# A change to a kernel

A Trainium2 kernel in raw Bass. Each change is traced through the code before it is run; then its result is given, and at the end why.

## The inputs

From the reference program:

~~~python
kernel_name = 'mk_gnn_preln_d4_gnn_r32_772ee2'
~~~

The reference program's inputs, by name, type and shape:

~~~text
x: float32 [3125, 96]
src: int32 [53125]
dst: int32 [53125]
edge_attr_4: float32 [53125, 4]
L0_gnn_W_in: float32 [96, 96]
L0_gnn_b_in: float32 [96]
L0_gnn_gcn_W: float32 [3, 96, 96]
L0_gnn_gcn_b: float32 [3, 96]
L0_gnn_W_out: float32 [96, 96]
L0_gnn_b_out: float32 [96]
L1_gnn_W_node: float32 [96, 96]
L1_gnn_b_node: float32 [96]
L1_gnn_g_node: float32 [96]
L1_gnn_beta_node: float32 [96]
L1_gnn_W_edge: float32 [4, 96]
L1_gnn_b_edge: float32 [96]
L1_gnn_g_edge: float32 [96]
L1_gnn_beta_edge: float32 [96]
L1_gnn_W_msg: float32 [288, 96]
L1_gnn_b_msg: float32 [96]
L1_gnn_g_msg: float32 [96]
L1_gnn_beta_msg: float32 [96]
L2_gnn_W: float32 [96, 96]
L2_gnn_att_src: float32 [96]
L2_gnn_att_dst: float32 [96]
L2_gnn_bias: float32 [96]
L3_gnn_Wl: float32 [96, 96]
L3_gnn_bl: float32 [96]
L3_gnn_Wr: float32 [96, 96]
L3_gnn_gamma: float32 [96]
L3_gnn_beta: float32 [96]
~~~

## The kernel

This version passes the check below. Parts that the changes do not touch are left out, as marked.

~~~python
import concourse.bass as bass
import numpy as np
from concourse import mybir
from contextlib import ExitStack
DT = mybir.dt
ALU = mybir.AluOpType
ACT = mybir.ActivationFunctionType
AX = mybir.AxisListType
N, E, D, DE = 3125, 53125, 96, 4
# ... lines 10 to 27 stand in the diff
LN_EPS = 1e-5
BN_EPS = 1e-5
LOGIT_BOUND = 40.0
# ... lines 31 to 33 left out
def build_program(nc, x, dst_tiles, src_tiles, dst_lanes, dst_runs, src_runs, edge_attr_T, weights_T,
                  weights_msg_edge, edge_W, edge_cols, bias_rows, out):
    fp32, fp16, bf16, i32, i16, u32 = DT.float32, DT.float16, DT.bfloat16, DT.int32, DT.int16, DT.uint32
    ctx = ExitStack()
    with ctx:
        def sb(name, shape, dt):
            return ctx.enter_context(nc.sbuf_tensor(name, shape, dt))
        def sem(name):
            return ctx.enter_context(nc.semaphore(name))
        def carver(region):
            at = [0]
            def take(lanes, words):
                piece = region[0:lanes, at[0]:at[0] + words]
                at[0] += words
                assert at[0] <= region.shape[1], at[0]
                return piece
            return take
        P_dram = nc.dram_tensor("src_part", [N, D], fp32).ap()
        Q_dram = nc.dram_tensor("dst_part", [N, D], fp32).ap()
        F_dram = nc.dram_tensor("dst_part_at_first_edge", [E, D], fp32).ap()
        S_dram = nc.dram_tensor("running_sums", [E, D], fp32).ap()
        F_runs = F_dram.rearrange("(p j) c -> p j c", p=P)
        S_runs = S_dram.rearrange("(p j) c -> p j c", p=P)
        CT = sb("counts_T", [P, B, NPAD], fp16)
        CT_words = CT[:, :, :].rearrange("p b n -> p (b n)").bitcast(fp32)
        NWORDS = B * NPAD // 2
# ... lines 60 to 72 stand in the diff
        upto_pos = sb("edges_upto", [P, 2, B], fp32)
        dinv = sb("dinv", [P, B], fp32)
        lnm = sb("lnm", [P, B], fp32)
        lnv = sb("lnv", [P, B], fp32)
        row_of = sb("row_of", [P, 2, B], i32)
        bn_rows = sb("bn_rows", [P, 2, D], fp32)
# ... lines 79 to 85 stand in the diff
        cols = take(RR, 3 * RC).rearrange("p (r c) -> p r c", r=3)
        e_dst = take(RR, RC * P).bitcast(i32)
        e_src = take(RR, RC * P).bitcast(i32)
        f_q, f_r = take(RR, RC * P), take(RR, RC * P)
        sel = take(RR, RC * S // 2).bitcast(fp16).rearrange("p (c s) -> p c s", c=RC)
        sel_a = take(RR, S // 2).bitcast(fp16)
        tq = take(RR, 4 * RC * P // 2 ).bitcast(fp16).rearrange("p (q c i) -> p q c i", q=4, c=RC)
# ... lines 93 to 104 stand in the diff
        run_ring = take(P, 2 * T).bitcast(i32).rearrange("p (r t) -> p r t", r=2)
# ... lines 106 to 117 stand in the diff
        RE = take(D, 2 * G * P).rearrange("p (s w) -> p s w", s=2)
        squares = take(P, G * P)
        SO, Dr = (take(P, 2 * G * D).rearrange("p (s k c) -> p s k c", s=2, k=G) for _ in range(2))
        same = take(P, T)
# ... lines 122 to 135 left out
        take = carver(AR)
        HS = take(P, B * (D + 1)).rearrange("p (b c) -> p b c", b=B)
# ... lines 138 to 150 left out
        H = AR[0:P, 0:2400].rearrange("p (b c) -> p b c", c=D)
        SPL = AR[0:P, 2400:4800].bitcast(fp16).rearrange("p (s b c) -> p s b c", s=2, c=D)
        take = carver(AR[:, 4800:6000])
        top_spread = take(P, P)
# ... lines 155 to 160 stand in the diff
        PS = ctx.enter_context(nc.psum_tensor("PS", [128, 4096], fp32))
        PT = [PS[:, 1024 * k:1024 * k + 640].rearrange("p (k c) -> p k c", c=128) for k in range(2)]
        PO = [PS[:, 2048 + 1024 * k:2048 + 1024 * k + 640].rearrange("p (k c) -> p k c", c=128) for k in range(2)]
# ... lines 164 to 170 stand in the diff
        att_w = sem("att_w")
        ends_ready, ends_psum = sem("ends_ready"), sem("ends_psum")
        att_added, att_bounded = sem("att_added"), sem("att_bounded")
        max_step, acc_T, diag_ready, row_psum = (
            sem("max_step"), sem("acc_T"), sem("diag_ready"), sem("row_psum"))
        att_cols, bend_done, exp_done, w_done, att_psum = (
# ... lines 177 to 185 stand in the diff
        ld_d = [sem(f"ld_d{k}") for k in range(2)]
        st_s = [sem(f"st_s{k}") for k in range(2)]
        rows_here = [sem(f"rows_here{k}") for k in range(4)]
        pq_ready, p_stored, q_stored, q_first, d_scattered = (
            sem("pq_ready"), sem("p_stored"), sem("q_stored"), sem("q_first"), sem("d_scattered"))
        pre_psum, pre_relu, src_in, z_ready, q_step, s_step, y_done, sq_done, sq_summed, rpart_psum = (
            sem("pre_psum"), sem("pre_relu"), sem("src_in"), sem("z_ready"), sem("q_step"), sem("s_step"), sem("y_done"),
# ... lines 193 to 195 left out
        def reach(eng, s, v):
            if not isinstance(v, int) or v > 0:
                eng.wait_ge(s, v)
# ... lines 199 to 208 left out
        def before(it, c, end=NCH):
            return not isinstance(it, int) or 4 * it + c < end
        def src_blocks(eng, body, last=True):
            for i in range(5):
                body(i, i)
            with eng.Fori(0, (B - 5) // 10 - (not last)) as it:
                for j in range(5, 15):
                    body(it * 10 + j, j % 10)
            if not last:
# ... lines 218 to 232 stand in the diff
        split_ready, agg_psum, agg_sbuf = sem("split_ready"), sem("agg_psum"), sem("agg_sbuf")
        var_ready, std_ready = sem("var_ready"), sem("std_ready")
        y_ready, bn_sum = sem("y_ready"), sem("bn_sum")
        tb_ones = sem("tb_ones")
        out_ready, stored = sem("out_ready"), sem("stored")
        block = ctx.enter_context(nc.Block())
        @block.sync
        def _(sp):
# ... lines 241 to 246 left out
            for k in range(8):
                sp.dma_start(WT[0:D, k, :], weights_T[k]).then_inc(ld_w, 16)
            sp.dma_start(WT[D:D + 1, :, :], bias_rows[0:8].rearrange("(o k) c -> o k c", o=1)).then_inc(ld_w, 16)
            sp.wait_ge(runs_below, 1)
            sp.dma_start(X[:, :, :], x.rearrange("(b p) c -> p b c", p=P)).then_inc(ld_x, 16)
            for k, row in enumerate((11, 12, 13, 4)):
# ... lines 253 to 267 stand in the diff
            sp.dma_start(WT[D:D + 1, 0:3, :], bias_rows[8:11].rearrange("(o k) c -> o k c", o=1)).then_inc(ld_w, 16)
            for k in range(4):
                sp.dma_start(ROWS[:, k, :], bias_rows[14 + k:15 + k, :].to_broadcast([P, D])).then_inc(ld_p, 16)
# ... lines 271 to 275 left out
            def load_idx(it, c):
                slot, used = ring(it, c, 4)
# ... lines 278 to 286 left out
            def load_attr_and_dst(it, c):
                slot, i = c % 2, it * 4 + c
# ... lines 289 to 315 left out
            for k in range(2):
                sp.dma_start(ROWS[:, k, :], bias_rows[21 + k:22 + k, :].to_broadcast([P, D])).then_inc(ld_p, 16)
            for g in range(NG):
                sp.wait_ge(out_ready, g + 1)
                sp.dma_start(out.rearrange("(b p) c -> p b c", p=P)[:, G * g:G * g + G, :], X[:, G * g:G * g + G, :]
                             ).then_inc(stored, 16)
# ... lines 322 to 328 stand in the diff
                      allow_small_or_imprecise_dtypes=True).then_inc(pool_consts, 1)
# ... lines 330 to 344 stand in the diff
                    if n >= 2:
                        pool.wait_ge(runs_counted, n - 1)
                    pool.indirect_dma_start(out=run_ring[:, n % 2, :], out_offset=None, in_=dst_runs,
# ... lines 348 to 354 stand in the diff
                                        ).then_inc(d_scattered, 16)
            pool.wait_ge(q_stored, 16)
            pool.wait_ge(q_step, 1)
            pool.indirect_dma_start(out=QB[:, 0, 0, :], out_offset=None, in_=Q_dram,
                                    in_offset=bass.IndirectOffsetOnAxis(ap=dst_first[:, :].bitcast(u32), axis=0)).then_inc(q_first, 16)
# ... lines 360 to 389 left out
        def _(dve):
            chain = [0]
            def link(ins):
                chain[0] += 1
                ins.then_inc(dve_chain, 1)
                dve.wait_ge(dve_chain, chain[0])
            def floor_div(out, in_, d):
                link(dve.tensor_scalar(out, in_, 1.0 / d, 0.5 / d - 0.5, ALU.mult, ALU.add))
                link(dve.tensor_scalar(out, out, ROUND, ROUND, ALU.add, ALU.subtract))
            r_w0, r_w1, r_d, r_z, r_cum, r_o, r_next, r_v = (rows[:, k, :] for k in range(8))
            dve.wait_ge(ld_rows, 32)
            floor_div(r_w0, rows_i[:, 0, :], W)
            floor_div(r_w1, rows_i[:, 1, :], W)
# ... lines 403 to 409 stand in the diff
            link(dve.tensor_copy(r_next[:, 0:T - 1], r_o[:, 1:T]))
            dve.tensor_tensor(r_v, r_w0, r_o, ALU.subtract).then_inc(step_rows, 1)
            dve.wait_ge(ld_edges, 48)
            floor_div(f_q, e_src, P)
# ... lines 414 to 434 left out
            HALF = S // 2
            dve.wait_ge(step_tables, 1)
            for h in range(2):
                s = slice(h * HALF, (h + 1) * HALF)
                ps = [PS[0:P, (4 * h + q) * 512:(4 * h + q) * 512 + HALF] for q in range(4)]
                link(dve.tensor_copy(keyL[:, s], ps[0]))
# ... lines 441 to 487 stand in the diff
            def over_blocks(v, nb=B):
                return v.unsqueeze(2).to_broadcast([P, nb, D])
            def over_nodes(v, nb=B):
                return v.to_broadcast([P, nb, D])
            def rsqrt(v):
                n_chain[0] += 1
                dve.wait_ge(std_ready, n_chain[0])
                link(dve.reciprocal(v, v))
# ... lines 496 to 539 left out
            def split(scale, scaled_first):
                reach(dve, agg_psum, len(PB) * n_split[0])
                n_split[0] += 1
                for k in range(len(PB)):
# ... lines 544 to 546 left out
                    dve.scalar_tensor_tensor(SPL[:, 1, bl, :], v, scale, SPL[:, 0, bl, :], ALU.mult, ALU.subtract
                                             ).then_inc(split_ready, 1)
            def summed_products(use):
                for k in range(len(PB)):
                    bl, nb = blocks_of(k)
                    dve.wait_ge(prod_psum, n_prod[0] + 1)
# ... lines 553 to 576 stand in the diff
            layer_norm()
            def to_h(bl, ps, g):
# ... lines 579 to 583 left out
            for l in range(3):
# ... lines 585 to 588 left out
                def conv(k, bl, nb, ps):
# ... lines 590 to 593 left out
                    if k == len(PB) - 1 and l == 2:
                        ins.then_inc(h_ready, 1)
                    else:
                        link(ins)
# ... lines 598 to 609 stand in the diff
            n_bn = [0]
            def sum_nodes(v, row):
                dve.tensor_reduce(row, v.rearrange("p b c -> p c b"), AX.X, ALU.add).then_inc(y_ready, 1)
                n_bn[0] += 1
                dve.wait_ge(bn_sum, n_bn[0])
            def batch_norm(v, square, gamma, beta, use, then=None):
                mean, scale = bn_rows[:, 0:1, :], bn_rows[:, 1:2, :]
# ... lines 617 to 861 left out
            batch_norm(H, Y, ROWS[:, 0:1, :], ROWS[:, 1:2, :],
                       use=lambda bl: dve.scalar_tensor_tensor(X[:, bl, :], H[:, bl, :], 0.0, X[:, bl, :], ALU.max, ALU.add
                                                               ).then_inc(out_ready, 1))
# ... lines 865 to 871 stand in the diff
                                     start=True, stop=True)
            last.then_inc(step_cols, 1)
            pe.wait_ge(tile_tables, 1)
            HALF = S // 2
            for h in range(2):
                for q in range(4):
                    for c in range(RC):
                        last = pe.matmul(PS[0:P, (4 * h + q) * 512:(4 * h + q) * 512 + HALF], tq[:, q, c, :],
                                         sel[:, c, h * HALF:(h + 1) * HALF], start=(c == 0), stop=(c == RC - 1))
            last.then_inc(step_tables, 1)
            pe.wait_ge(runs_below, 1)
            pe.wait_ge(step_tables_used, 1)
            for q in range(2):
                for b in range(B):
# ... lines 886 to 913 stand in the diff
                pe.wait_ge(prod_used, n_prod[0]) if n_prod[0] else None
                for g in range(NG):
# ... lines 916 to 920 left out
                    for k in range(G):
                        last = pe.transpose(PT[n_t[0] % 2][0:D, k, 0:P], H[:, g * G + k, :], ident[:, :])
# ... lines 923 to 925 left out
            def products(w, rows_in, more=None):
                for g in range(NG):
                    if n_prod[0] >= 2:
                        pe.wait_ge(prod_used, n_prod[0] - 1)
                    for k in range(G):
                        n0 = (g * G + k) * P
                        last = pe.matmul(PO[n_prod[0] % 2][0:P, k, 0:D], TB[0:rows_in, n0:n0 + P], WT[0:rows_in, w, :],
                                         start=True, stop=True)
                        if more is not None:
# ... lines 935 to 941 stand in the diff
                    n0, nn = PB[k]
                    for s in range(2):
                        last = pe.matmul(PS[0:D, 512 * (k % 4):512 * (k % 4) + nn],
                                         SPL[:, s, b, :] if isinstance(b, int) else SPL[:, s, bass.ds(b, 1), :].rearrange("p o c -> p (o c)"),
                                         CT[:, b, n0:n0 + nn] if isinstance(b, int) else CT[:, bass.ds(b, 1), n0:n0 + nn].rearrange("p o n -> p (o n)"),
                                         start=first and s == 0, stop=final and s == 1)
                    return last
                def product(k):
                    n0, nn = PB[k]
                    pe.wait_ge(agg_sbuf, done + k + 1)
                    reach(pe, prod_used, n_prod[0] - 1)
                    for c in range(nn // P):
                        last = pe.matmul(PO[n_prod[0] % 2][0:P, c, 0:D], TB[0:D, n0 + c * P:n0 + (c + 1) * P], WT[0:D, w, :],
                                         start=True, stop=True)
                    last.then_inc(prod_psum, 1)
# ... lines 957 to 981 stand in the diff
            for l in range(3):
                pe.wait_ge(top_ready, l + 1)
# ... lines 984 to 992 stand in the diff
            products(6, D)
            products(5, D + 1)
# ... lines 995 to 1002 left out
            def pre(it, c):
# ... lines 1004 to 1006 left out
                for k in range(G):
                    last = pe.matmul(psE[:, k, :], eW[:, :], ea[:, slot, k * P:(k + 1) * P], start=True, stop=True)
                last.then_inc(pre_psum, 1)
            def edge_step(it, c):
# ... lines 1011 to 1013 left out
                for k in range(G):
                    last = pe.matmul(psR[c % 2][:, k, :], RE[:, c % 2, k * P:(k + 1) * P], W3[:, :], start=True, stop=True)
# ... lines 1016 to 1024 left out
            for g in range(NG):
# ... lines 1026 to 1028 left out
                for k in range(G):
                    last = pe.matmul(PO[n_prod[0] % 2][0:P, k, 0:D], tail_hot[g * G + k], SO[:, 0, G - 1, :], start=True, stop=True)
# ... lines 1031 to 1054 left out
            for k, (n0, nn) in enumerate(DST):
                nc_ = nn // P
                reach(pe, ox_ready, k - 1)
                def weighted(i, slot):
# ... lines 1059 to 1064 left out
                    for c in range(nc_):
                        last = pe.matmul(PSO[k % 2][:, c, 0:D + 1], att[:, slot % 5, c * P:(c + 1) * P],
# ... lines 1067 to 1071 left out
                for c in range(nc_):
                    last = pe.matmul(PSO[k % 2][:, c, 0:D + 1], att[:, (B - 1) % 5, c * P:(c + 1) * P], HS[:, B - 1, :],
# ... lines 1074 to 1080 left out
        def _(act):
            n_t, n_prod, n_agg, n_var = [0], [0], [0], [0]
            def root(v):
                n_var[0] += 1
                act.wait_ge(var_ready, n_var[0])
                act.activation(v, v, ACT.Sqrt).then_inc(std_ready, 1)
            def transposes():
                if n_prod[0]:
                    act.wait_ge(prod_psum, n_prod[0])
                for g in range(NG):
                    act.wait_ge(hT_psum, n_t[0] + 1)
                    act.activation(TB[0:D, g * G * P:(g + 1) * G * P].rearrange("p (k n) -> p k n", k=G),
                                   PT[n_t[0] % 2][0:D, :, 0:P], ACT.Copy).then_inc(hT_sbuf, 1)
# ... lines 1094 to 1164 stand in the diff
            root(lnv[:, :])
            transposes()
# ... lines 1167 to 1230 left out
    zeros = np.zeros(D, np.float32)
# ... lines 1232 to 1234 left out
    rows = [i["L0_gnn_b_in"], zeros, zeros, zeros, i["L0_gnn_b_out"], i["L1_gnn_b_node"], zeros, i["L1_gnn_b_msg"],
            zeros, i["L3_gnn_bl"], zeros, *i[gcn + "b"],
            *(i["L1_gnn_" + k] for k in ("g_node", "beta_node", "g_msg", "beta_msg")),
            *(i["L2_gnn_" + k] for k in ("att_src", "att_dst", "bias")), i["L3_gnn_gamma"], i["L3_gnn_beta"]]
# ... lines 1239 to 1255 left out
~~~

## The check

Each version is built for the chip and then run in the instruction-level simulator with its race detector on. The run must end, and the outputs must be finite and agree with the reference within bounds. A version can fail by a data race, a semaphore race, a deadlock, NaN or inf, wrong values, a read of memory that it has not written, or a refusal by the build. The simulator fills memory that was never written with NaN and refuses most reads of bytes that still belong to an earlier tile.

## Change 1, to the kernel above

~~~diff
--- before.py
+++ after.py
@@ -10,18 +10,22 @@
 P = 125
 B = N // P
 T = E // P
-W = 10
+W = 20
 NWIN = -(-N // W)
-NPAD = NWIN * W
+NPAD = N + 1
 U = 8
 S = -(-(T + NWIN - 1) // U) * U
-RING = 4
-AHEAD = 3
-SPAD = S + AHEAD
+SLOTS = 6
+HOTS = 6
+PER_WAIT = 4
 RC, RR = 5, T // 5
 ROUND = 12582912.0
 G = 5
 NG = B // G
+ST = 500
+NST = -(-E // ST)
+UNITS = 3 * 7 * B
+STAT_AT = {i * UNITS // NST: i for i in range(NST)}
 PB = [(b * 500, min(500, N - b * 500)) for b in range(7)]
 DST = PB[-1:] + PB[:-1]
 NCH = T // G
@@ -60,13 +64,11 @@
         CT_own = [CT[:, :, :].rearrange("p b n -> p (b n)")[:, 0:(B - 1) * (NPAD + P)].rearrange("p (b w) -> p b w", b=B - 1)[:, :, 0:P],
                   CT[:, B - 1:B, (B - 1) * P:B * P]]
         SETUP = 12600
-        POOL_ZEROS, DVE_ZEROS = 5600, 4400
         X = sb("X", [P, B, D], fp32)
         AR = sb("arena", [128, 9125], fp32)
         ident = sb("ident", [P, P], fp32)
         identb = sb("identb", [P, P], bf16)
         ones = sb("ones", [P, P], fp32)
-        iota_w = sb("iota_w", [P, B * W], i16)
         WT = sb("weights", [D + 1, 8, D], fp32)
         ROWS = sb("node_row_params", [P, 4, D], fp32)
         node_id = sb("node_id", [P, B], fp32)
@@ -79,7 +81,7 @@
         W3 = sb("W3", [D, D], fp32)
         eW = sb("eW", [DE + 1, D], fp32)
         ecols = sb("ecols", [D, 6], fp32)
-        tcol = iota_w[0:D, :].bitcast(fp32)[:, 0:D + 1]
+        esum = sb("esum", [D, 2, NST], fp32)
         take = carver(CT_words[:, NWORDS - SETUP:NWORDS])
         rows = take(1, 8 * T).rearrange("p (r t) -> p r t", r=8)
         rows_i = take(1, 2 * T).bitcast(i32).rearrange("p (r t) -> p r t", r=2)
@@ -93,12 +95,13 @@
         wrow = take(P, S)
         trow = take(P, S)
         take = carver(AR)
-        keyL = take(P, SPAD)
-        keyR = take(P, SPAD)
+        keyL = take(P, S)
+        keyR = take(P, S)
         onehotL = take(P, U * 64).bitcast(bf16).rearrange("p (r k) -> p r k", r=U)[:, :, 0:P]
-        dist = take(P, U * 64).bitcast(bf16).rearrange("p (r k) -> p r k", r=U)[:, :, 0:P]
-        onehotR = take(P, 4 * B * W // 2).bitcast(fp16).rearrange("p (r k) -> p r k", r=4)
-        win_addr = take(1, S).bitcast(i32)
+        onehotR = take(P, U * B * W // 2).bitcast(fp16).rearrange("p (r k) -> p r k", r=U)
+        slot_at = take(1, S).bitcast(i32)
+        slot_wait = take(1, S // PER_WAIT).bitcast(i32)
+        steps_upto = take(1, 2 * P).bitcast(i32)
         iota_s = take(P, S // 2).bitcast(i16)
         below_words = take(P, 3126)
         below = below_words.bitcast(bf16).rearrange("p (q n) -> p q n", q=2)
@@ -106,12 +109,11 @@
         node_edge, counted = take(P, 2 * B), take(P, 2 * B)
         run_last = take(P, 1).bitcast(i32)
         ones_b = take(P, 1).bitcast(bf16)[:, 0:1]
-        zeros = take(P, G * D)
-        esum = take(D, 2 * NCH).rearrange("p (q i) -> p q i", q=2)
-        take = carver(below_words)
-        attr = take(DE + 1, G * P)
-        feat = take(D, G * P)
-        feat_sq = take(D, G * P)
+        zeros = below_words[:, 0:G * D]
+        wlast, wdiv = below_words[0:1, 0:S], below_words[0:1, S:2 * S]
+        wsign = [below_words[0:P, 2 * S:3 * S], below_words[0:P, 4 * S:5 * S]]
+        iota_w = below_words[:, 3 * S:3 * S + B * W // 2].bitcast(i16)
+        upto_col = counted[:, 2 * B - 2:2 * B]
         iota_n = X[:, :, :].rearrange("p b c -> p (b c)").bitcast(i16)[:, 0:3126]
         take = carver(AR)
         ea = take(DE + 1, 2 * G * P).rearrange("p (s w) -> p s w", s=2)
@@ -155,6 +157,9 @@
         maxima = take(P, len(PB))
         top, half_scale, unscale = take(P, 1), take(P, 1), take(P, 1)
         dinv_unscaled = take(P, B)
+        spare = take(P, 2 * ST)
+        attr = spare[0:DE + 1, :].rearrange("p (s w) -> p s w", s=2)
+        tcol = spare[0:D, 0:D + 1]
         Y = AR[0:P, 2400:4800].rearrange("p (b c) -> p b c", c=D)
         TB = AR[0:D + 1, 6000:9125]
         TMP = [AR[0:P, 6000 + n0:6000 + n0 + nn // P * D].rearrange("p (b c) -> p b c", c=D) for n0, nn in PB]
@@ -164,7 +169,8 @@
         psR = [PS[0:P, 1024 * k:1024 * k + 640].rearrange("p (k c) -> p k c", c=128)[:, :, 0:D] for k in (1, 2)]
         psE = PT[0][0:D, :, 0:P]
         msg_sq = PS[0:P, 3072:3072 + G * D]
-        psF = PS[0:D, 2048:2688].rearrange("p (k c) -> p k c", c=128)[:, :, 0:P]
+        psF = [PS[0:D, 512 * k:512 * k + ST] for k in (5, 7)]
+        slots = [PS[0:P, 512 * k:512 * k + B * W] for k in range(SLOTS)]
         PSA = PS[0:P, 1024:1536].rearrange("p (c n) -> p c n", c=4)
         att_rows = [[PS[0:P, 512 * (3 + 2 * k + r):512 * (3 + 2 * k + r) + 512] for r in range(2)] for k in range(2)]
         PSO = [PS[0:P, 512 * k:512 * k + 512].rearrange("p (c n) -> p c n", c=4) for k in range(2)]
@@ -177,9 +183,11 @@
             sem("att_cols"), sem("bend_done"), sem("exp_done"), sem("w_done"), sem("att_psum"))
         turns = sem("turns")
         ox_ready, tanh_done = sem("ox_ready"), sem("tanh_done")
-        d_zero, zeros_set = sem("d_zero"), sem("zeros_set")
-        attr_ones, ld_attr, sq_read, sq_total = sem("attr_ones"), sem("ld_attr"), sem("sq_read"), sem("sq_total")
-        ea_ones, stat_pre, feat_free, stat_sums = sem("ea_ones"), sem("stat_pre"), sem("feat_free"), sem("stat_sums")
+        d_zero = [sem(f"d_zero{k}") for k in range(5)]
+        zeros_set = sem("zeros_set")
+        attr_ones, sq_read, sq_total = sem("attr_ones"), sem("sq_read"), sem("sq_total")
+        ld_attr = [sem(f"ld_attr{k}") for k in range(2)]
+        ea_ones, stat_pre, feat_here, stat_sums = sem("ea_ones"), sem("stat_pre"), sem("feat_here"), sem("stat_sums")
         edge_shift, edge_const, edge_const_psum, ld_e = sem("edge_shift"), sem("edge_const"), sem("edge_const_psum"), sem("ld_e")
         ld_ea = [sem(f"ld_ea{k}") for k in range(2)]
         ld_idx = [sem(f"ld_idx{k}") for k in range(4)]
@@ -218,15 +226,15 @@
                 for i in range(B - 10, B - 1):
                     body(i, i % 10)
         ld_edges, ld_rows, ld_w, ld_x, ld_p = sem("ld_edges"), sem("ld_rows"), sem("ld_w"), sem("ld_x"), sem("ld_p")
-        pool_consts, counts_zero = sem("pool_consts"), sem("counts_zero")
+        pool_consts = sem("pool_consts")
         dve_chain = sem("dve_chain")
         step_rows, step_cols, tile_tables, step_tables, step_tables_used = (
             sem("step_rows"), sem("step_cols"), sem("tile_tables"), sem("step_tables"), sem("step_tables_used"))
         runs_below, runs_below_sum, run_rows_known, runs_counted = (
             sem("runs_below"), sem("runs_below_sum"), sem("run_rows_known"), sem("runs_counted"))
         run_rows_here = [sem(f"run_rows_here{k}") for k in range(2)]
-        left_dist, left_hot = sem("left_dist"), sem("left_hot")
-        onehots, step_counts, counts_added = sem("onehots"), sem("step_counts"), sem("counts_added")
+        upto_cols, win_tables, win_iota, hots_zero = sem("upto_cols"), sem("win_tables"), sem("win_iota"), sem("hots_zero")
+        onehots, step_counts, window_out, slot_free = sem("onehots"), sem("step_counts"), sem("window_out"), sem("slot_free")
         h_ready, hT_psum, hT_sbuf = sem("h_ready"), sem("hT_psum"), sem("hT_sbuf")
         prod_psum, prod_used = sem("prod_psum"), sem("prod_used")
         top_ready = sem("top_ready")
@@ -253,15 +261,15 @@
                 sp.dma_start(ROWS[:, k, :], bias_rows[row:row + 1, :].to_broadcast([P, D])).then_inc(ld_p, 16)
             for dram, tile in ((edge_W, eW[:, :]), (edge_cols, ecols[:, 0:2]), (weights_msg_edge, W3[:, :])):
                 sp.dma_start(tile, dram).then_inc(ld_e, 16)
+            sp.wait_ge(zeros_set, 1)
+            for i in range(NCH):
+                reach(sp, d_zero[i % 5], 16 * (i // 5))
+                sp.dma_start(F_runs[:, i * G:i * G + G, :], zeros.rearrange("p (k c) -> p k c", k=G)).then_inc(d_zero[i % 5], 16)
             sp.wait_ge(attr_ones, 1)
-            sp.wait_ge(zeros_set, 1)
-            def load_attr(i):
-                sp.dma_start(attr[0:DE, :], edge_attr_T[:, bass.ds(i * (G * P), G * P)]).then_inc(ld_attr, 16)
-                sp.dma_start(F_runs[:, bass.ds(i * G, G), :], zeros.rearrange("p (k c) -> p k c", k=G)).then_inc(d_zero, 16)
-            load_attr(0)
-            with sp.Fori(1, NCH) as i:
-                sp.wait_ge(stat_pre, i)
-                load_attr(i)
+            for i in range(NST):
+                n = min(ST, E - i * ST)
+                reach(sp, stat_pre, i - 1)
+                sp.dma_start(attr[0:DE, i % 2, 0:n], edge_attr_T[:, i * ST:i * ST + n]).then_inc(ld_attr[i % 2], 16)
             sp.wait_ge(layer_done, 1)
             for k in range(3):
                 sp.dma_start(WT[0:D, k, :], weights_T[8 + k]).then_inc(ld_w, 16)
@@ -322,7 +330,6 @@
             sp.wait_ge(stored, 16 * NG)
         @block.gpsimd
         def _(pool):
-            pool.iota(iota_w[:, :], pattern=[[1, B * W]], base=0, channel_multiplier=0).then_inc(pool_consts, 1)
             pool.iota(iota_s, pattern=[[1, S]], base=0, channel_multiplier=0).then_inc(pool_consts, 1)
             pool.iota(iota_n, pattern=[[1, 3126]], base=0, channel_multiplier=0).then_inc(pool_consts, 1)
             pool.iota(node_id[:, :], pattern=[[P, B]], base=0, channel_multiplier=1,
@@ -330,15 +337,18 @@
             pool.memset(ident[:, :], 0.0).then_inc(pool_consts, 1)
             pool.memset(ones[:, :], 1.0).then_inc(pool_consts, 1)
             pool.memset(ones_b, 1.0).then_inc(pool_consts, 1)
-            pool.wait_ge(pool_consts, 7)
+            pool.wait_ge(pool_consts, 6)
             pool.affine_select(out=ident[:, :], in_=ident[:, :], compare_op=ALU.not_equal, fill=1.0,
                                base=0, pattern=[[-1, P]], channel_multiplier=1).then_inc(pool_consts, 1)
-            pool.wait_ge(pool_consts, 8)
+            pool.wait_ge(pool_consts, 7)
             pool.tensor_copy(identb[:, :], ident[:, :]).then_inc(pool_consts, 1)
-            pool.memset(CT_words[:, 0:NWORDS - SETUP], 0.0).then_inc(counts_zero, 1)
+            pool.memset(onehotL[:, 0, :], 0.0).then_inc(hots_zero, 1)
+            pool.memset(onehotR[:, 0, :], 0.0).then_inc(hots_zero, 1)
+            pool.wait_ge(runs_below_sum, 1)
+            pool.iota(iota_w, pattern=[[1, B * W]], base=0, channel_multiplier=0).then_inc(win_iota, 1)
+            pool.wait_ge(run_rows_known, 1)
+            pool.wait_ge(win_tables, 2)
             pool.memset(zeros, 0.0).then_inc(zeros_set, 1)
-            pool.wait_ge(run_rows_known, 1)
-            pool.memset(CT_words[:, NWORDS - SETUP:NWORDS - SETUP + POOL_ZEROS], 0.0).then_inc(counts_zero, 1)
             for q in range(2):
                 for b in range(B):
                     n = q * B + b
@@ -348,7 +358,8 @@
                                             in_offset=bass.IndirectOffsetOnAxis(ap=row_of[:, q, b:b + 1].bitcast(u32), axis=0)
                                             ).then_inc(run_rows_here[n % 2], 16)
             pool.wait_ge(pq_ready, 1)
-            pool.wait_ge(d_zero, 16 * NCH)
+            for k in range(5):
+                pool.wait_ge(d_zero[k], 16 * (NCH // 5))
             for b in range(B):
                 pool.indirect_dma_start(out=F_dram, out_offset=bass.IndirectOffsetOnAxis(ap=row_of[:, 0, b:b + 1].bitcast(u32), axis=0),
                                         in_=H[:, b, :], in_offset=None, bounds_check=E - 1, oob_is_err=False
@@ -403,7 +414,7 @@
             link(dve.tensor_tensor(r_d, r_w1, r_w0, ALU.subtract))
             link(dve.memset(r_z, 0.0))
             link(dve.tensor_tensor_scan(r_cum, r_d, r_z, 0.0, ALU.add, ALU.add))
-            dve.wait_ge(pool_consts, 9)
+            dve.wait_ge(pool_consts, 8)
             link(dve.tensor_tensor(r_o, r_cum, r_d, ALU.subtract))
             link(dve.tensor_tensor(r_o, r_o, iota_s[0:1, 0:T], ALU.add))
             link(dve.memset(r_next, 30000.0))
@@ -441,47 +452,36 @@
                 link(dve.tensor_tensor(wrow[:, s], ps[3], iota_s[:, s], ALU.add))
                 link(dve.tensor_tensor(trow[:, s], ps[1], wrow[:, s], ALU.subtract))
                 link(dve.scalar_tensor_tensor(keyR[:, s], trow[:, s], float(B * W), ps[2], ALU.mult, ALU.add))
-            link(dve.memset(keyL[:, S:SPAD], -1.0))
-            link(dve.memset(keyR[:, S:SPAD], -1.0))
-            dve.tensor_scalar(win_addr, wrow[0:1, :], float(NWIN - 1), None, ALU.min).then_inc(step_tables_used, 1)
-            dve.wait_ge(step_tables_used, 1)
+            dve.engine_nop().then_inc(step_tables_used, 1)
             dve.wait_ge(runs_below_sum, 1)
             link(dve.tensor_scalar(upto_pos[:, :, :], PS[0:P, 0:2 * B].rearrange("p (q b) -> p q b", q=2), float(P - 1), None, ALU.min))
             link(dve.tensor_scalar(node_edge[:, 0:B], node_id[:, :], 0.5, None, ALU.add))
             link(dve.tensor_scalar(node_edge[:, B:2 * B], node_id[:, :], 0.5, None, ALU.subtract))
             dve.tensor_copy(row_of[:, :, :], upto_pos[:, :, :]).then_inc(run_rows_known, 1)
-            dve.memset(CT_words[:, NWORDS - DVE_ZEROS:NWORDS], 0.0).then_inc(counts_zero, 1)
-            dve.memset(attr, 1.0).then_inc(attr_ones, 1)
-            dve.engine_nop().then_inc(feat_free, 1)
-            dve.wait_ge(counts_zero, 4)
-            def onehot(slot, n):
-                dve.tensor_scalar(onehotR[:, slot, :], iota_w[:, :], keyR[:, bass.ds(n, 1)], None, ALU.is_equal).then_inc(onehots, 1)
-            for n in range(AHEAD):
-                onehot(n, n)
-            dve.engine_nop().then_inc(counts_added, RING)
-            def count_adds(first, steps):
-                _, win = nc.values_load_multi_w_load_instructions(
-                    win_addr[0:1, bass.ds(first, steps)], engines=[mybir.EngineType.DVE], min_val=0, max_val=NWIN - 1,
-                    skip_runtime_bounds_check_because="a sorted list's windows, clamped to the last")
-                for j in range(steps):
-                    if (j + AHEAD) % U == U - 1:
-                        dve.tensor_scalar(onehotL[:, U - 1, :], iota_w[:, 0:P], keyL[:, bass.ds(first + (j + AHEAD), 1)], None, ALU.is_equal)
-                    onehot((j + AHEAD) % 4, first + (j + AHEAD))
-                    dve.wait_ge(step_counts, first + (j + 1))
-                    dve.wait_ge(counts_added, first + (j + RING))
-                    window = CT[:, :, bass.ds(win[j] * W, W)]
-                    dve.tensor_tensor(window, window, PS[0:P, 512 * (j % RING):512 * (j % RING) + B * W].rearrange("p (b w) -> p b w", b=B),
-                                      ALU.add).then_inc(counts_added, 1)
-            with dve.Fori(0, S // (2 * U)) as it:
-                count_adds(it * (2 * U), 2 * U)
-            if S % (2 * U):
-                count_adds(S - U, U)
+            dve.wait_ge(run_rows_known, 1)
+            link(dve.tensor_scalar(wlast, wrow[0:1, :], float(NWIN - 1), None, ALU.min))
+            floor_div(wdiv, wlast, SLOTS)
+            link(dve.scalar_tensor_tensor(wdiv, wdiv, -float(SLOTS), wlast, ALU.mult, ALU.add))
+            link(dve.tensor_scalar(slot_at, wdiv, 512.0, None, ALU.mult))
+            link(dve.tensor_scalar(slot_wait, wlast.rearrange("p (g j) -> p g j", j=PER_WAIT)[:, :, PER_WAIT - 1], 1.0, None, ALU.add))
+            dve.engine_nop().then_inc(win_tables, 1)
+            dve.wait_ge(step_counts, 1 + U)
+            dve.tensor_scalar(steps_upto, PS[0:1, 7 * 512:7 * 512 + 2 * P], 0.5, 0.5 * S + (1.0 + U), ALU.mult, ALU.add).then_inc(win_tables, 1)
+            dve.wait_ge(win_iota, 1)
+            dve.wait_ge(slot_free, SLOTS)
+            with dve.Fori(0, S // U) as it:
+                for j in range(U):
+                    s = it * U + j
+                    dve.wait_ge(step_counts, it * U + (j + 2))
+                    dve.tensor_scalar(onehotL[:, j, :], iota_w[:, 0:P], keyL[:, bass.ds(s, 1)], None, ALU.is_equal)
+                    dve.tensor_scalar(onehotR[:, j, :], iota_w[:, :], keyR[:, bass.ds(s, 1)], None, ALU.is_equal).then_inc(onehots, 1)
             dve.wait_ge(runs_counted, 2 * B)
             link(dve.tensor_scalar(counted, counted, 0.5, 0.5 * T, ALU.mult, ALU.add))
             link(dve.scalar_tensor_tensor(upto_pos[:, :, :], upto_pos[:, :, :], float(T),
                                           counted.rearrange("p (q b) -> p q b", q=2), ALU.mult, ALU.add))
             link(dve.tensor_tensor(deg[:, :], upto_pos[:, 0, :], upto_pos[:, 1, :], ALU.subtract))
-            dve.wait_ge(counts_added, S + RING)
+            dve.wait_ge(window_out, NWIN)
+            dve.memset(attr, 1.0).then_inc(attr_ones, 1)
             for own in CT_own:
                 link(dve.tensor_tensor(own, own, identb[:, :].unsqueeze(1).to_broadcast([P, own.shape[1], P]), ALU.add))
             n_prod, n_chain = [0], [0]
@@ -553,24 +553,6 @@
                     use(k, bl, nb, PO[n_prod[0] % 2][0:P, 0:nb, 0:D])
                     n_prod[0] += 1
                 dve.wait_ge(prod_used, n_prod[0])
-            s_ = lambda k: ecols[:, k:k + 1]
-            dve.wait_ge(stat_sums, NCH)
-            dve.wait_ge(ld_e, 48)
-            link(dve.tensor_reduce(ecols[:, 3:5], esum, AX.X, ALU.add))
-            link(dve.tensor_scalar(ecols[:, 3:5], ecols[:, 3:5], 1.0 / E, None, ALU.mult))
-            link(dve.tensor_tensor(s_(5), s_(3), s_(2), ALU.add))
-            link(dve.tensor_tensor(s_(5), s_(5), s_(5), ALU.mult))
-            link(dve.tensor_tensor(s_(4), s_(4), s_(5), ALU.subtract))
-            dve.tensor_scalar(s_(4), s_(4), 0.0, BN_EPS, ALU.max, ALU.add).then_inc(var_ready, 1)
-            rsqrt(s_(4))
-            link(dve.tensor_tensor(s_(4), s_(4), s_(0), ALU.mult))
-            link(dve.tensor_tensor(s_(5), s_(3), s_(4), ALU.mult))
-            link(dve.memset(tcol, 0.0))
-            dve.tensor_tensor(tcol[:, D:D + 1], s_(1), s_(5), ALU.subtract).then_inc(edge_const, 1)
-            dve.wait_ge(edge_const_psum, 1)
-            dve.wait_ge(ld_w, 144)
-            link(dve.tensor_scalar(W3[:, :], W3[:, :], s_(4), None, ALU.mult))
-            link(dve.tensor_tensor(WT[D:D + 1, 7, :], WT[D:D + 1, 7, :], PS[D:D + 1, 0:D], ALU.add))
             dve.tensor_scalar(dinv[:, :], deg[:, :], 1.0, None, ALU.add).then_inc(var_ready, 1)
             rsqrt(dinv[:, :])
             dve.wait_ge(ld_x, 16)
@@ -598,12 +580,30 @@
                     if l < 2:
                         scaled(k)
                 summed_products(conv)
+            s_ = lambda k: ecols[:, k:k + 1]
+            dve.wait_ge(stat_sums, NST)
+            dve.wait_ge(ld_e, 48)
+            link(dve.tensor_reduce(ecols[:, 3:5], esum[:, :, :], AX.X, ALU.add))
+            link(dve.tensor_scalar(ecols[:, 3:5], ecols[:, 3:5], 1.0 / E, None, ALU.mult))
+            link(dve.tensor_tensor(s_(5), s_(3), s_(2), ALU.add))
+            link(dve.tensor_tensor(s_(5), s_(5), s_(5), ALU.mult))
+            link(dve.tensor_tensor(s_(4), s_(4), s_(5), ALU.subtract))
+            dve.tensor_scalar(s_(4), s_(4), 0.0, BN_EPS, ALU.max, ALU.add).then_inc(var_ready, 1)
+            rsqrt(s_(4))
+            link(dve.tensor_tensor(s_(4), s_(4), s_(0), ALU.mult))
+            link(dve.tensor_tensor(s_(5), s_(3), s_(4), ALU.mult))
+            link(dve.memset(tcol, 0.0))
+            dve.tensor_tensor(tcol[:, D:D + 1], s_(1), s_(5), ALU.subtract).then_inc(edge_const, 1)
             def to_x(bl, ps, g):
                 dve.tensor_tensor(X[:, bl, :], ps, X[:, bl, :], ALU.add).then_inc(prod_used, 1)
                 dve.wait_ge(prod_used, n_prod[0] + 1)
                 deviations(bl, G)
             products(to_x)
             dve.engine_nop().then_inc(layer_done, 1)
+            dve.wait_ge(edge_const_psum, 1)
+            dve.wait_ge(ld_w, 144)
+            link(dve.tensor_scalar(W3[:, :], W3[:, :], s_(4), None, ALU.mult))
+            link(dve.tensor_tensor(WT[D:D + 1, 7, :], WT[D:D + 1, 7, :], PS[D:D + 1, 0:D], ALU.add))
             layer_norm(known=True)
             def relu_to_y(bl, ps, g):
                 dve.tensor_scalar(Y[:, bl, :], ps, 0.0, None, ALU.max).then_inc(prod_used, 1)
@@ -865,7 +865,7 @@
         @block.tensor
         def _(pe):
             pe.wait_ge(step_rows, 1)
-            pe.wait_ge(pool_consts, 9)
+            pe.wait_ge(pool_consts, 8)
             for k, r in enumerate((5, 6, 7)):
                 for c in range(RC):
                     last = pe.matmul(PS[0:RR, k * RC + c:k * RC + c + 1], rows[:, r, c * RR:(c + 1) * RR], ones[0:1, 0:1],
@@ -886,28 +886,30 @@
                     last = pe.matmul(PS[0:P, q * B + b:q * B + b + 1], below[:, q, b * P:(b + 1) * P], ones_b, start=True, stop=True)
             last.then_inc(runs_below_sum, 1)
             pe.wait_ge(run_rows_known, 1)
-            def count_step(it, j):
-                pe.wait_ge(onehots, it * U + (j + 1))
-                if j % 4 == 0:
-                    pe.wait_ge(left_hot, it * 2 + (j // 4 + 1))
-                pe.wait_ge(counts_added, it * U + (j + 1))
-                pe.matmul(PS[0:P, 512 * (j % RING):512 * (j % RING) + B * W], onehotL[:, j, :], onehotR[:, j % 4, :],
-                          start=True, stop=True).then_inc(step_counts, 1)
-            stats = NCH
-            pe.wait_ge(ld_e, 48)
-            with pe.Fori(0, stats) as it:
+            pe.wait_ge(upto_cols, 2)
+            for q in range(2):
+                last = pe.matmul(PS[0:1, 7 * 512 + q * P:7 * 512 + (q + 1) * P], upto_col[:, q:q + 1], ident[:, :], start=True, stop=True)
+            last.then_inc(step_counts, 1 + U)
+            pe.wait_ge(hots_zero, 2)
+            for k in range(SLOTS):
+                last = pe.matmul(slots[k], onehotL[:, 0, :], onehotR[:, 0, :], start=True, stop=True)
+            last.then_inc(slot_free, SLOTS)
+            pe.wait_ge(win_tables, 2)
+            freed = pe.alloc_register("windows_freed")
+            with pe.Fori(0, S // U) as it:
+                _, at = nc.values_load_multi_w_load_instructions(
+                    slot_at[0:1, bass.ds(it * U, U)], engines=[mybir.EngineType.PE], min_val=0, max_val=512 * (SLOTS - 1),
+                    skip_runtime_bounds_check_because="a remainder by the number of slots, times a bank")
+                _, free = nc.values_load_multi_w_load_instructions(
+                    slot_wait[0:1, bass.ds(it * (U // PER_WAIT), U // PER_WAIT)], engines=[mybir.EngineType.PE], min_val=1, max_val=NWIN,
+                    skip_runtime_bounds_check_because="a window that is clamped to the last, plus one")
                 for j in range(U):
-                    count_step(it, j)
-                    if j == 0:
-                        pe.wait_ge(ld_attr, it * 16 + 16)
-                        pe.wait_ge(feat_free, it + 1)
-                    if j < G:
-                        last = pe.matmul(psF[:, j, :], eW[:, :], attr[:, j * P:(j + 1) * P], start=True, stop=True)
-                    if j == G - 1:
-                        last.then_inc(stat_pre, 1)
-            with pe.Fori(stats, S // U) as it:
-                for j in range(U):
-                    count_step(it, j)
+                    if j % PER_WAIT == 0:
+                        pe.reg_alu(freed, free[j // PER_WAIT], 1, ALU.max)
+                        pe.wait_ge(slot_free, freed)
+                    pe.wait_ge(onehots, it * U + (j + 1))
+                    pe.matmul(PS[0:P, bass.ds(at[j], B * W)], onehotL[:, j, :], onehotR[:, j, :], start=False, stop=True,
+                              skip_group_check=True).then_inc(step_counts, 1)
             n_t, n_prod, n_agg = [0], [0], [0]
             n_h = [0]
             def transposes(grouped=False):
@@ -935,7 +937,12 @@
                             last = pe.matmul(PO[n_prod[0] % 2][0:P, k, D:D + 2], TB[0:D, n0:n0 + P], more, start=True, stop=True)
                     last.then_inc(prod_psum, 1)
                     n_prod[0] += 1
-            def edge_sums(w):
+            def feature_matmul(i):
+                n = min(ST, E - i * ST)
+                pe.wait_ge(ld_attr[i % 2], (i // 2 + 1) * 16)
+                reach(pe, stat_sums, i - 1)
+                pe.matmul(psF[i % 2][:, 0:n], eW[:, :], attr[:, i % 2, 0:n], start=True, stop=True).then_inc(stat_pre, 1)
+            def edge_sums(w, layer=None):
                 done = len(PB) * n_agg[0]
                 n_agg[0] += 1
                 def src_block(k, b, first=False, final=False):
@@ -957,25 +964,20 @@
                     n_prod[0] += 1
                 for k in range(len(PB)):
                     reach(pe, agg_sbuf, done + k - 3)
-                    if k == 0:
-                        for b in range(B - 1):
-                            if b % 4 == 0:
-                                pe.wait_ge(split_ready, done + b // 4 + 1)
-                            src_block(k, b, first=b == 0)
-                        pe.wait_ge(split_ready, done + len(PB))
-                    else:
-                        for b in range(4):
-                            src_block(k, b, first=b == 0)
-                        product(k - 1)
-                        with pe.Fori(0, 4) as it:
-                            for j in range(5):
-                                src_block(k, it * 5 + (j + 4))
-                    src_block(k, B - 1, final=True).then_inc(agg_psum, 1)
+                    for b in range(B):
+                        if k == 0 and b % 4 == 0:
+                            pe.wait_ge(split_ready, done + b // 4 + 1)
+                        last = src_block(k, b, first=b == 0, final=b == B - 1)
+                        if b == B - 1:
+                            last.then_inc(agg_psum, 1)
+                        if k and b == 3:
+                            product(k - 1)
+                        if layer is not None and (layer * len(PB) + k) * B + b in STAT_AT:
+                            feature_matmul(STAT_AT[(layer * len(PB) + k) * B + b])
                 product(len(PB) - 1)
             pe.wait_ge(ld_w, 144)
-            pe.wait_ge(counts_added, RING + S)
-            pe.wait_ge(edge_const, 1)
-            pe.matmul(PS[0:D + 1, 0:D], tcol, W3[:, :], start=True, stop=True).then_inc(edge_const_psum, 1)
+            pe.wait_ge(window_out, NWIN)
+            pe.wait_ge(ld_e, 48)
             pe.wait_ge(tb_ones, 1)
             transposes(grouped=True)
             products(0, D + 1)
@@ -984,9 +986,12 @@
                 reach(pe, prod_used, n_prod[0] - 1)
                 pe.matmul(PO[n_prod[0] % 2][0:P, 0, 0:P], top_spread, ident[:, :], start=True, stop=True).then_inc(prod_psum, 1)
                 n_prod[0] += 1
-                edge_sums(1 + l)
+                edge_sums(1 + l, l)
             transposes()
+            pe.wait_ge(stat_sums, NST)
             products(4, D)
+            pe.wait_ge(edge_const, 1)
+            pe.matmul(PS[0:D + 1, 0:D], tcol, W3[:, :], start=True, stop=True).then_inc(edge_const_psum, 1)
             transposes(grouped=True)
             pe.wait_ge(tb_ones, 2)
             products(7, D + 1)
@@ -1094,71 +1099,68 @@
                     n_t[0] += 1
             def ones_row():
                 act.activation(TB[D:D + 1, :], ones[D:D + 1, 0:1].to_broadcast([1, N]), ACT.Copy).then_inc(tb_ones, 1)
-            def agg_out():
+            def feature_sums(i):
+                n = min(ST, E - i * ST)
+                v = psF[i % 2][:, 0:n]
+                act.wait_ge(stat_pre, i + 1)
+                act.activation(v, v, ACT.Relu, accum_out=esum[:, 0, i:i + 1]).then_inc(feat_here, 1)
+                act.wait_ge(feat_here, i + 1)
+                if i == 0:
+                    act.activation(ecols[:, 2:3], esum[:, 0, 0:1], ACT.Copy, scale=-1.0 / ST).then_inc(edge_shift, 1)
+                    act.wait_ge(edge_shift, 1)
+                act.activation(v, v, ACT.Square, bias=ecols[:, 2:3], accum_out=esum[:, 1, i:i + 1]).then_inc(stat_sums, 1)
+            def agg_out(layer=None):
                 for k, (n0, nn) in enumerate(PB):
+                    if layer is not None:
+                        first = (layer * len(PB) + k) * B
+                        for u in range(first, first + B):
+                            if u in STAT_AT:
+                                feature_sums(STAT_AT[u])
                     act.wait_ge(agg_psum, n_agg[0] + 1)
                     act.activation(TB[0:D, n0:n0 + nn], PS[0:D, 512 * (k % 4):512 * (k % 4) + nn], ACT.Copy).then_inc(agg_sbuf, 1)
                     n_agg[0] += 1
-            def left_onehots(it, h):
-                reach(act, left_hot, it * 2 + (h - 1))
-                js = range(4 * h, 4 * h + 4 - h)
-                for j in js:
-                    act.activation(dist[:, j, :], iota_w[:, 0:P], ACT.Abs, bias=keyL[:, bass.ds(it * U + j, 1)],
-                                   scale=-1.0).then_inc(left_dist, 1)
-                act.wait_ge(left_dist, it * (U - 1) + js[-1] + 1)
-                reach(act, step_counts, it * U + 4 * (h - 1))
-                act.activation(onehotL[:, js[0]:js[-1] + 1, :], dist[:, js[0]:js[-1] + 1, :], ACT.Relu,
-                               bias=ones[:, 0:1], scale=-1.0).then_inc(left_hot, 1)
-            def count_row(it, r):
-                act.wait_ge(run_rows_here[r], it * 16 + 16)
-                act.activation(run_ring[:, r, :], run_ring[:, r, :], ACT.Sign, bias=node_edge[:, bass.ds(it * 2 + r, 1)],
-                               scale=-1.0, accum_out=counted[:, bass.ds(it * 2 + r, 1)]).then_inc(runs_counted, 1)
+            def count_row(n):
+                act.wait_ge(run_rows_here[n % 2], n // 2 * 16 + 16)
+                act.activation(run_ring[:, n % 2, :], run_ring[:, n % 2, :], ACT.Sign, bias=node_edge[:, n:n + 1],
+                               scale=-1.0, accum_out=counted[:, n:n + 1]).then_inc(runs_counted, 1)
+            def clear(k):
+                act.activation(slots[k], ones[0:P, 0:1].to_broadcast([P, B * W]), ACT.Copy, scale=0.0).then_inc(slot_free, 1)
             act.wait_ge(run_rows_known, 1)
-            act.activation(CT_words[:, NWORDS - SETUP + POOL_ZEROS:NWORDS - DVE_ZEROS],
-                           ones[0:P, 0:1].to_broadcast([P, SETUP - POOL_ZEROS - DVE_ZEROS]), ACT.Copy, scale=0.0).then_inc(counts_zero, 1)
-            act.wait_ge(runs_below_sum, 1)
-            def feature_sum(i):
-                act.wait_ge(stat_pre, i + 1)
-                reach(act, stat_sums, i)
-                act.activation(feat.rearrange("p (k n) -> p k n", k=G), psF, ACT.Relu,
-                               accum_out=esum[:, 0, bass.ds(i, 1)]).then_inc(feat_free, 1)
-            def feature_squares(i):
-                act.wait_ge(feat_free, i + 2)
-                if isinstance(i, int):
-                    act.activation(ecols[:, 2:3], esum[:, 0, 0:1], ACT.Copy, scale=-1.0 / (G * P)).then_inc(edge_shift, 1)
-                    act.wait_ge(edge_shift, 1)
-                act.activation(feat_sq, feat, ACT.Square, bias=ecols[:, 2:3],
-                               accum_out=esum[:, 1, bass.ds(i, 1)]).then_inc(stat_sums, 1)
-            def round_of(it, rows, stats=True):
-                left_onehots(it + 1, 0)
-                if rows:
-                    count_row(it, 0)
-                if stats:
-                    feature_sum(it)
-                left_onehots(it + 1, 1)
-                if rows:
-                    count_row(it, 1)
-                if stats:
-                    feature_squares(it)
-            left_onehots(0, 0)
-            left_onehots(0, 1)
-            round_of(0, True)
-            with act.Fori(1, B) as it:
-                round_of(it, True)
-            with act.Fori(B, NCH) as it:
-                round_of(it, False)
-            with act.Fori(NCH, S // U - 1) as it:
-                round_of(it, False, False)
-            root(ecols[:, 4:5])
-            act.wait_ge(d_zero, 16 * NCH)
+            for q in range(2):
+                act.activation(wsign[q], wrow, ACT.Sign, bias=node_edge[:, q:q + 1], scale=-1.0, accum_out=upto_col[:, q:q + 1]
+                               ).then_inc(upto_cols, 1)
+            act.wait_ge(win_tables, 2)
+            steps = act.alloc_register("steps_upto")
+            for w in range(NWIN):
+                if w % U == 0:
+                    n = min(U, NWIN - 1 - w)
+                    _, upto = nc.values_load_multi_w_load_instructions(
+                        steps_upto[0:1, w:w + n], engines=[mybir.EngineType.Activation], min_val=1 + U, max_val=S + 1 + U,
+                        skip_runtime_bounds_check_because="a count of steps, plus what the count starts from")
+                n = min(W, N - w * W)
+                if w < NWIN - 1:
+                    act.reg_alu(steps, upto[w % U], 1, ALU.max)
+                    act.wait_ge(step_counts, steps)
+                else:
+                    act.wait_ge(step_counts, S + 1 + U)
+                act.activation(CT[:, :, w * W:w * W + n], slots[w % SLOTS].rearrange("p (b w) -> p b w", b=B)[:, :, 0:n], ACT.Copy
+                               ).then_inc(window_out, 1)
+                if w:
+                    act.wait_ge(window_out, w)
+                    clear((w - 1) % SLOTS)
+                if w % 3 == 2 and w // 3 < 2 * B:
+                    count_row(w // 3)
+            for k in range(5):
+                act.wait_ge(d_zero[k], 16 * (NCH // 5))
             root(dinv[:, :])
             root(lnv[:, :])
             ones_row()
             transposes()
             n_prod[0] += NG
             for l in range(3):
-                agg_out()
+                agg_out(l)
                 n_prod[0] += len(PB) + 1
+            root(ecols[:, 4:5])
             transposes()
             ones_row()
             n_prod[0] += NG
~~~

### Trace

1. The diff in order.
   - Constants: W 10→20, NWIN=157, NPAD=3126, SLOTS=6, ST=500, NST=107, UNITS=525, STAT_AT.
   - Buffers: iota_w, wlast, wdiv, wsign and zeros move into `below_words`; attr and tcol move into `spare`; `esum` becomes its own tensor.
   - PSUM: psF on banks 5 and 7, slots on banks 0-5, the upto row on bank 7.
   - Semaphores: d_zero ×5, ld_attr ×2, window_out, slot_free, win_tables, upto_cols, hots_zero, win_iota, feat_here.
   - SP: the zero stores and attr loads. Pool: iota and memsets. DVE: tables and one-hots. PE: accumulating count matmuls and interleaved features. ACT: evacuation of windows, clears, row counts, statistics.

2. Sizes. E=53125, P=125, B=25, T=425. T+NWIN-1=581, so S=584, a multiple of 8 (73 trips). B·W=500 fp32, 2000 bytes, inside a bank. Keys reach below 425·... only as trow·500+offset; lanes are matched against an iota of 500 in int16. S//PER_WAIT=146 and U//PER_WAIT=2 agree.

3. Arena space in words: keyL and keyR 1168, onehotL 512, onehotR 8·500/2=2000, slot_at 584, slot_wait 146, steps_upto 250, iota_s 292, below 3126. The sum is 8078. Then 50+50 for node_edge and counted, 1, 1, and any item on the one unprinted line between `below` and `node_edge`. That leaves 945 of 9125. `below_words` holds zeros 0:480, wlast 0:584, wdiv 584:1168, wsign 1168:1752 and 2336:2920, iota_w 1752:2002. iota_w lies between the two wsign pieces, so none of these overlap except zeros with wlast.

4. Who still reads `below` when these are written? PE reads it for runs_below_sum. iota_w waits `runs_below_sum`; wlast follows it on DVE; wsign follows run_rows_known. Is zeros written over wlast while live? Pool waits `win_tables` 2. The first increment comes after linked ops reading wlast, so they are complete. This closes.

5. steps_upto is `[0:1, 2*P]`, 250 entries. A window w needs the number of steps whose window is ≤ w. ACT Sign gives sign(node_edge − wrow): node_edge[:, q] for q=0,1 is node_id+0.5 for node_id=q·125+p, so column q covers windows q·125+p. Its sum is (#≤) − (#>) = 2c−S, and 0.5·sum+0.5·S+(1+U) = c+9. Step_counts starts at 1+U=9 and adds one per step. The wait for w is therefore 9+c. wrow past the last entry is clamped only in wlast, and windows below NWIN-1 do not depend on it. The last window waits S+9=593. The load of w:w+n uses n=min(8,156−w); at w=152, n=4, and w=156 is not a multiple of 8. min_val=9 fits c≥0.

6. Does DVE read the bank-7 row after PE wrote it? `dve.wait_ge(step_counts, 1+U)` follows `last.then_inc(step_counts, 1 + U)`. Increments of 9 by an engine instruction are used elsewhere (`counts_added, RING`). PE reads ident, set before pool_consts 8, and upto_col behind upto_cols 2. The matmul is K=125, M=1, N=125: exact for small integers. upto_col lies at counted 48:50; count_row(48) and (49) overwrite it later, at w=146 and 149, long after win_tables 2, for which ACT waited. Good.

7. pool_consts: the increments are iota_s, iota_n, node_id, ident, ones, ones_b = 6, then 7, then 8. Waits 6, 7, 8 match. Pool→Pool on ident is waited.

8. Initial slot zeroing. onehotL[:,0] and onehotR[:,0] are memset with no prior wait; PE waits hots_zero 2. Banks 0-5 get start=True with zero operands: 0·0=0, bits set on all 500 columns over 125 partitions. The keyL and other PSUM readers on banks 0-7 are finished: DVE's step_tables_used and the upto_pos read precede run_rows_known, for which PE waits. Does Pool's memset collide with other tables in the arena? Within this carve the onehot addresses overlap no other table. Which DVE instruction first writes onehotL[0]? It waits slot_free SLOTS, which follows the zero matmuls, and step_counts 2 is already met.

9. Accumulation into slots with start=False: bits stay set. After evacuation ACT writes zero via Copy scale 0.0; the ACT write leaves the bits, so matmuls add onto 0. No first_mm lands on banks 0-5 in this span; bank 7 had two. Seed 0 is the safe value by the Trainium skill's PSUM page.

10. slot_free values. Window w uses slot w%6. The first 6 come from PE; clear after window w−1 evacuated increments to 6+w. Using window v needs clears of window v−6, slot_free ≥6+(v−6)+1=v+1. slot_wait = wlast at the 4th step of each group +1 = v+1. In a group of four steps the largest window governs. Could that deadlock? A group whose last step is window v needs windows up to v−6 cleared, and these must be complete before the group starts. A group of four steps spans at most 4 windows (each step advances at most one, with S≥T+NWIN−1), so its first step is ≥v−3; window v−6 is finished with earlier steps. Clearing it needs evacuation, then ACT reaching w=v−5, which must be evacuated too, as clear follows window w's evacuation: v−5 < v−3, also complete. No cycle. ACT's waiting for steps_upto of v−5 counts only steps before the group.

11. PSUM bank collisions between PE and ACT. ACT evacuates window w's bank after all its steps. PE enters that slot only after its clear. ACT clears (w−1)%6 while PE is elsewhere. count_row is in SBUF. The padding steps go to window 156 by clamp; all 593 are waited. Are step matmuls with the clamped window zero? Keys of unused steps were harmless with the former clamp, and the same trow is used.

12. DVE ring of one-hots. At step s, reuse of onehotR[j] needs matmul s−8: step_counts ≥9+(s−8+1)=s+2. The wait is `it * U + (j + 2)`, which equals s+2. onehotL has no increment, but onehotR on the same queue follows it; onehotL's write must be complete when PE reads at onehots s+1. The DVE queue is strict FIFO and in-order, and the previous kernel likewise relied on it for slot 7. A writer earlier in DVE completes before a later one's increment.

13. ACT count_row order. Pool waits runs_counted n−1 before gather n; ACT calls n=w//3 for w%3==2: w=2..149 gives n=0..49, all 50 rows, under 157 windows. DVE waits 50 after its loop. Accum_out goes to distinct columns. run_ring sits in the arena tail or another carve, its line unchanged.

14. CT. The matrix is no longer zeroed: each window writes [:, :, w·20: +n], last n=3125−3120=5, covering columns 0..3124 of 3126. The column 3125 pad is unread by src_block (n0+nn ≤3125). But CT_own's first view runs over `(B-1)*(NPAD+P)` flattened with row width NPAD+P, taking 0:P: b·3251+0:125, which is block b columns 125b..125b+124: correct, up to 24·3251=78024 ≤ 78150. Setup tables sit in CT's last 12600 words: wrow is there! NWORDS=25·3126/2=39075; the setup starts at word 26475, fp16 element 52950, b ≥ 16.9. ACT's window writes overwrite wrow, rows and trow in the tail. wrow's last readers are ACT wsign (upto_cols) and DVE wlast; ACT waits win_tables 2, so both are done. keyR reads trow earlier. PE's table matmuls were done. Pool's dst_first and run_ring are not in that carve, as run_ring follows `take = carver(AR)` lines.

15. Setup size: unchanged except via S. Formerly S was 744 for W=10 (NWIN 313, 737→744); smaller now. The diag add waits window_out 157.

16. attr: spare occupies AR 4800+ words. The carve has 125+7+3+25+… ≤1200 with 1000 for spare: top_spread 125, maxima 7, three singles, dinv_unscaled 25 = 160; 1160 total of 1200, barring the six lines 155-160, which the diff shows whole. The region at 4960..5960 overlaps slot tables and below in the arena. attr is memset after window_out NWIN. Row zeros: `below_words` begins at 1168+512+2000+584+146+250+292=4952, so zeros is 4952:5432, and attr starts at 4960. SP's zero stores read `zeros` [0:125, 480 words]; DVE memsets attr 0:5 partitions there with 1.0 after window_out and runs_counted. Is there a wait on d_zero in DVE before that? None is printed: DVE waits `runs_counted` and `window_out`; ACT waits d_zero only after all windows. The memset follows directly after window_out.

17. Does anything else order the stores? SP's stores start after win_tables 2, 85 DMAs, each of 125·480·4=240 KB. SP waits only attr_ones after issuing all of them; DVE does not wait for SP. SP issue of store i waits `d_zero[i%5], 16*(i//5)`, but no wait ties DVE to d_zero. The overlap on partitions 0-4, words 4960..5432 is a read by DMA against a DVE write. Pool's iota for X-based counting gives no edge either. Pool's q_first chain is later. A detector on ordering would report it, though at runtime the stores (about 150 µs) probably finish before 584 count steps.

18. Is the arena offset certain? The unseen line between `below = …` and node_edge comes after zeros' base, and the carve lines before it are all printed. The spare offset: 4800+125+7+3+25=4960 if no unseen take intervenes; lines 155-160 printed are `maxima`, top, dinv_unscaled, with top_spread just above. So the overlap stands. Later H writes at 0:2400 and SPL at 2400:4800 miss zeros; top_spread (4800:4925) misses it too.

19. Does the race detector judge by ordering or by actual overlap in time? If by simulated time, the count loop matters: each step has two DVE ops, about 0.7 µs, so 584 steps exceed 400 µs, while 85 stores at 240 KB total 20.4 MB, near 150 µs on the 5 engines that 125 partitions give, at about 27 GB/s each. By vector clock, the missing wait is a fault. A detector that records semaphore order would flag it.

20. Other places. Feature statistics: psF banks 5 and 7 against PO (banks 4-5, 6-7): PO k occupies 2048+1024k..+640, so banks 4,5 and 6,7. product(k) writes PO[..][:, c, :] for c<4, columns 0..511, bank 4 or 6 only (nn//P=4 or 1). psF at 5 and 7 is free of those; products(0) uses k up to 4 in bank 5, whose DVE read precedes the splits. ACT's reads of psF[i] and PE's reuse are held by stat_sums i−1. ld_attr buffer reuse is held by stat_pre i−1. The relu→square chain waits feat_here. STAT_AT values at unit u are served by ACT before agg_psum of k, in the order of PE's feature matmuls.

21. Weighing. The counting scheme, slot values and statistics chain close. What stays open is the DVE `memset(attr, 1.0)` over words that the `zeros` stores still read, with no d_zero wait on DVE. The forecast is a data race on the SBUF bytes shared by zeros and attr, tempered by the long time between them.

Verdict before the run: it fails with a data race (chance of passing: 42 in 100).

### Result

The version failed with a data race.

~~~text
RaceCondition: Single-core race (core 0)
WRITE(arena) without proper synchronization with prior op READ(arena) that updates d_zero0 to 272, but this WRITE only waited on d_zero0 >= 0. The prior op is SDMA packets on HWDGE queue of SP (qSPDynamicHW) engines 0,1,2,3,4 (#102 on engine 0).
Prior Instruction I-232 :  SP DMACopy wait:S[d_zero0]>=256 out=[dt.float32@dst_part_at_first_edge_set+38400:[[40800, 125], [1, 480]]] in=[dt.float32@arena_set+4952:[[9125, 125], [1, 480]]] queue=qSPDynamicHW mode=Copy oob_is_err=True cce_op=AluOpType.bypass single_packet=False ant_dge_precooked=True  update:S[d_zero0]+=16
Current Instruction I-2061 : DVE Memset wait:S[window_out]>=157 out=[dt.float32@arena_set+4960:[[9125, 5], [1, 1000]]] mode=Const constant=1065353216  update:S[attr_ones]++1
~~~

## Trying a fix

Step 16 found this fault: `zeros` begins at arena word 4952 and `attr` at 4960. The prior read is SP's store raising `d_zero0` to 272; the current write is DVE's `memset(attr, 1.0)`, ordered only by `window_out`. DVE needs completion of all five `d_zero` streams.

~~~diff
--- before.py
+++ after.py
@@ -482,4 +482,6 @@
             link(dve.tensor_tensor(deg[:, :], upto_pos[:, 0, :], upto_pos[:, 1, :], ALU.subtract))
             dve.wait_ge(window_out, NWIN)
+            for k in range(5):
+                dve.wait_ge(d_zero[k], 16 * (NCH // 5))
             dve.memset(attr, 1.0).then_inc(attr_ones, 1)
             for own in CT_own:
~~~

NCH is 85, so each semaphore ends at 16 · 17 = 272, and the five waits cover every store. The stores wait for `zeros_set`, never for `attr_ones`, so no cycle appears. The attribute loads and DVE's later writes to `dinv_unscaled`, which shares words 4952 to 4959, also come after these waits. No space changes. The remaining risk is a second fault in the interleaved statistics or the later arena reuse, which this early stop may have hidden. Chance of passing: 77 in 100.

The patched version passed the check.

The run bears out that the DVE memset lacked the `d_zero` waits; the patched version was not run on a chip. The patch cures the fault and keeps the shared words. It gives up only the overlap of unfinished zero stores with the memset, the attribute loads and DVE's work up to `rsqrt(dinv[:, :])`. That call already waits for ACT's root, which comes after ACT's own waits for the five counts. "ordered only by `window_out`" is too narrow: DVE also waits `runs_counted`, though neither orders the stores. DVE's later writes to `dinv_unscaled` are a guess at left-out lines.

## Why change 1 failed

By the Trainium skill's page on DMA, only the full semaphore count shows that a transfer is done. ACT and Pool wait for the five counts, but nothing that DVE waits for before the memset depends on those waits. Before the change `zeros` was its own `take(P, G * D)`, apart from `attr`.

On a chip the fault is real. A late store would write 1.0 into `F_dram` instead of zero. The count loop is probably far longer than the stores, so a nominal run may escape it (not run).

The trace in hindsight. The forecast was right, for the right cause, and steps 16 to 18 decided it. On step 19, the message names a missing wait on `d_zero0` and gives no times.

Step 3, "That leaves 945", is false. `run_ring` takes 2·425 = 850 words of the same carve, so 95 remain, and it still fits. `run_ring` is also the line called "unprinted".

Step 6 says "Increments of 9 by an engine instruction are used elsewhere (`counts_added, RING`)". RING is 4, and that line is removed.

Step 16 says the region "overlaps slot tables". `slot_at` and `slot_wait` end at word 4410, so only `below_words` is overlapped.

Step 10's "each step advances at most one" does not follow from the size of S. `r_d` is `r_w1 - r_w0` within a tile, so a window without edges between two tiles would be skipped. The patched version keeps that line and passed, which shows no more than that the checked inputs did not fail by it.

Step 11's "all 593 are waited" mixes two counts: there are 584 steps, and 593 is the semaphore value, 584 + 9.

Step 20's order of the bank 5 read rests partly on left-out lines. The step also leaves out that `products(0, D + 1)` writes bank 7 through `PO[1]` at k = 4, where `psF[1]` lies.

To carry over. When a change moves a DMA source into an arena region that a later carve reuses, compute both word ranges and check that the first overlapping write is ordered after the reads of every DMA that may still be reading, for instance by the full count on each of their semaphores. The writing engine may wait for the counts itself, or wait for something another engine does after it has waited for them.
